# A change to a kernel

A Trainium2 kernel in raw Bass for eight cores. Each change is traced through the code before it is run; then its result is given, and at the end why.

## The kernel

This version passes the check below. Parts that the changes do not touch are left out, as marked.

~~~python
from contextlib import ExitStack
import concourse.bass as bass
from concourse import mybir
P = 128
F32 = mybir.dt.float32
F32R = mybir.dt.float32r
ALU = mybir.AluOpType
ACT = mybir.ActivationFunctionType
CORES = 8
EPS = 1e-5
C, I, F, O = range(4)
COLUMN_OF_GATE = {I: 0, F: 1, O: 2, C: 3}
def at_least(eng, sem, value):
    if value > 0:
        eng.wait_ge(sem, value)
def basis_columns(D):
    half = D // 2
    spans = [(0, half + 2)] * (half // P) + [(0, D)] + [(half, D)] * (half // P - 1)
    starts = [sum(b - a for a, b in spans[:r]) for r in range(len(spans) + 1)]
    return spans, starts
def build(nc, x, w, u, gate_bias, spectrum, spectrum_edge, basis_hi, basis_lo, ffn_bias, blocks_of, out):
    T, B, D = x.shape
    H = u.shape[0]
    KC = D // P
    HALF = D // 2
    assert B == P and D == H == 512 and KC == 4
    SPANS, STARTS = basis_columns(D)
    def gates_of(t):
        return [C, I, O] if t == 0 else [C, I, F, O]
    X_ORDER = [(0, C), (1, C), (0, I), (1, I), (0, O), (1, O), (1, F)]
    X_ORDER += [(t, g) for t in range(2, T) for g in gates_of(t)]
    def x_count(t, g):
        return X_ORDER.index((t, g)) + 1
    def h_count(t, g):
        return 4 * (t - 1) + g + 1
    def last_x_part(t):
        return max(x_count(t, g) for g in gates_of(t))
    def bank_of(t, g):
        return {C: F, I: Y_BANK, O: X2_BANK}[g] if t == 0 else g
    def read_before(t, g):
        if t < 2:
            return (C, 1) if (t, g) == (1, F) else None
        return g, t - 1 if g == F else t
    def seed_count(t, g):
        assert t > 0
        return t
    W_GATES = [C, I, O, F]
    U_GATES = [C, I, F, O]
    WEIGHTS = [("w", g) for g in W_GATES] + [("u", g) for g in U_GATES]
    def pieces(load):
        if load == WEIGHTS[0]:
            return [slice(k, k + 1) for k in range(KC)]
        return [slice(0, 2), slice(2, 4)]
    def split_count(load, piece):
        return sum(len(pieces(l)) for l in WEIGHTS[:WEIGHTS.index(load)]) + piece + 1
    ALL_SPLIT = split_count(WEIGHTS[-1], len(pieces(WEIGHTS[-1])) - 1)
    LATE = 5
    EARLY_Y = 3
    H_BANK, X_BANK, X2_BANK, Y_BANK = 4, 5, 6, 7
    with ExitStack() as ctx:
        def sb(name, shape, dt=F32, where=ctx):
            return where.enter_context(nc.sbuf_tensor(name, shape, dt))
        def sem(name):
            return ctx.enter_context(nc.semaphore(name))
        def raw_and_rounded(name, shape, where=ctx):
            with ExitStack() as loading_raw:
                raw = sb(name + "_raw", shape, F32, loading_raw)
            return raw, sb(name, shape, F32R, where)
        psum = ctx.enter_context(nc.psum_tensor("psum", [P, 8, 512], F32))
        SPREAD_ORDER = (C, I, O, F)
        SPREAD_BANK = {C: F, I: Y_BANK, O: X2_BANK, F: H_BANK}
        M_BANKS = (X_BANK, X2_BANK, Y_BANK, H_BANK)
# ... lines 73 to 75 left out
        def statistics(name):
            return (sb(name + "_bn", [P, T, 6]), sb(name + "_mv", [P, T, 2]), sb(name + "_ve", [P, T, 1]),
                    sb(name + "_rstd", [P, T, 1]))
# ... lines 79 to 82 left out
        y_offset = sb("y_offset", [P, T, 2])
        X_FIRST, X2_RING, Y_RING = 4, 3, 2
        x_tile = sb("x_tile", [P, X_FIRST, D])
        left_hi = [sb(f"left_hi{i}", [P, KC, P], F32R) for i in range(2)]
        left_lo = [sb(f"left_lo{i}", [P, KC, P], F32R) for i in range(2)]
        gate_io = sb("gate_io", [P, H])
        gate_c = sb("gate_c", [P, H])
        gate_f = sb("gate_f", [P, H])
        c_state = sb("c_state", [P, H])
        h_tile = sb("h_tile", [P, H])
        blank_hi = left_lo[1]
        xn = sb("xn", [P, D])
        bias_all = sb("bias_all", [P, 4, H])
        with ExitStack() as loading:
            bias_row = sb("bias_row", [4, H], F32, loading)
            bias_hi = sb("bias_hi", [4, H], F32R, loading)
            bias_lo = sb("bias_lo", [4, H], F32R, loading)
            pick = sb("pick", [4, 4, P], F32R, loading)
        with ExitStack() as folding_rows:
            stage = [sb(f"stage{r}", [P, KC, 512], F32, folding_rows) for r in range(2)]
            real_sum = sb("real_sum", [P, D], F32, folding_rows)
            edge = sb("edge", [P, 2, D], F32, folding_rows)
        with ExitStack() as making_g:
            g_hi = sb("g_hi", [P, KC, D], F32R, making_g)
            g_lo = [sb(f"g_lo{j}", [P, D], F32R, making_g) for j in range(KC)]
            m_sin = sb("m_sin", [P, 2, HALF], F32, making_g)
        xn2 = sb("xn2", [P, D])
        x2 = sb("x2", [P, D])
        x2_hi = [sb(f"x2_hi{i}", [P, KC, P], F32R) for i in range(X2_RING)]
        x2_lo = [sb(f"x2_lo{i}", [P, KC, P], F32R) for i in range(X2_RING)]
        y_tile = sb("y_tile", [P, Y_RING, D])
        ffn_bias_all = sb("ffn_bias_all", [P, D])
        x_late = sb("x_late", [P, D])
        with ExitStack() as transforming:
            t_hi_raw, t_hi = raw_and_rounded("t_hi", [P, STARTS[-1]], transforming)
            t_lo_raw, t_lo = raw_and_rounded("t_lo", [P, STARTS[-1]], transforming)
        x_after = sb("x_after", [P, T - X_FIRST - 1, D])
        sb("fill_after", [P, 2 * (STARTS[-1] + 4) - (T - X_FIRST - 1) * D])
        with ExitStack() as folding:
            f_hi = sb("f_hi", [P, KC, D], F32R, folding)
            f_raw, f_lo = raw_and_rounded("f_lo", [P, KC, D], folding)
        m_hi = sb("m_hi", [P, KC, D], F32R)
        m_raw, m_lo = raw_and_rounded("m_lo", [P, KC, D])
        w_hi, w_lo, w_raw = {}, {}, {}
        with ExitStack() as input_weights:
            w_hi[C] = sb("w_hi_c", [P, KC, H], F32R, input_weights)
            w_raw[C], w_lo[C] = raw_and_rounded("w_lo_c", [P, KC, H], input_weights)
# ... lines 130 to 147 left out
        BLOCK = 32
        NB = P // BLOCK
# ... lines 150 to 153 left out
        def blocks_in(kind, t):
            return {"x": gate_f, "h": gate_io, "x2": xn2}[kind]
        landing = {"x": xn, "h": gate_c, "x2": x2}
        def turns_before(kind, t):
            return len([s for s in range(t) if (kind, s) in turned_by_dma])
# ... lines 159 to 193 left out
        f_hi_ready = sem("f_hi_ready")
        f_lo_ready = sem("f_lo_ready")
        g_done = sem("g_done")
        g_hi_ready = sem("g_hi_ready")
        g_lo_ready = sem("g_lo_ready")
        m_done = sem("m_done")
        m_sin_ready = sem("m_sin_ready")
        m_unfolded = sem("m_unfolded")
        m_hi_ready = sem("m_hi_ready")
        m_lo_ready = sem("m_lo_ready")
        x_stat, h_stat, x1_stat, y_stat = (sem(n + "_stat") for n in ("x", "h", "x1", "y"))
        x_rstd_ready, h_rstd_ready, x1_rstd_ready, y_rstd_ready = (
            sem(n + "_rstd_ready") for n in ("x", "h", "x1", "y"))
# ... lines 207 to 225 left out
        h_turned = sem("h_turned")
        h_hi_ready = sem("h_hi_ready")
        h_lo_ready = sem("h_lo_ready")
        h_shift_ready = sem("h_shift_ready")
        x1_ready = sem("x1_ready")
        xn2_ready = sem("xn2_ready")
        x2_folded = sem("x2_folded")
        x2_turned = sem("x2_turned")
        x2_hi_ready = sem("x2_hi_ready")
        x2_lo_ready = sem("x2_lo_ready")
        y_done = sem("y_done")
        y_seeded = sem("y_seeded")
        y_offset_ready = sem("y_offset_ready")
# ... lines 239 to 248 left out
        HALVES = (slice(0, HALF), slice(HALF, D))
        LATE_BANKS = (Y_BANK, H_BANK, C, I)
        def y_banks(t):
            if t == T - 1:
                return list(zip((F, O), HALVES))
            return [(LATE_BANKS[max(0, t - (T - LATE))], slice(0, D))]
        WARM_PRODUCTS = 6
        G_ORDER = (2, 0, 1, 3)
        def m_count(bank):
            return G_ORDER.index(M_BANKS.index(bank)) + 1
        CHUNK_ORDER = [r for pair in range(KC // 2) for r in (pair, pair + KC // 2)]
        def wait_loaded(eng, load, piece):
            if load == WEIGHTS[0]:
                eng.wait_ge(first_loaded[piece], 16)
            else:
                eng.wait_ge(weight_loaded[load, piece], 16)
        def flat(tile):
            return tile[:].rearrange("p k n -> p (k n)")
        def out_engine(t):
            return "dve" if t == T - 4 else "pool"
        @block.sync
        def _(sp):
            def load_x(t):
                if t > X_FIRST:
                    sp.wait_ge(m_done, KC)
                sp.dma_start(x_at[t], x[t]).then_inc(x_loaded[t], 16)
            def write_blocks(kind, t):
                if (kind, t) in turned_by_dma:
                    sp.wait_ge(blocks_ready[kind], turns_before(kind, t) + 1)
                    sp.dma_start(blocks_of[kind, t], blocks_in(kind, t)[:]).then_inc(blocks_written[kind], 16)
            def read_blocks(kind, t):
                if (kind, t) in turned_by_dma:
                    sp.wait_ge(blocks_written[kind], 16 * (turns_before(kind, t) + 1))
                    source = blocks_of[kind, t].rearrange("(i c) (p e) -> p c i e", i=NB, p=NB)
                    place = landing[kind][:].rearrange("c (i e) -> c i e", i=NB)
                    for p in range(NB):
                        sp.dma_start(place[p * BLOCK:(p + 1) * BLOCK], source[p]).then_inc(landed[kind], 16)
            def load_piece(load, n):
                ks, place = pieces(load)[n], raw_of[load[0]][load[1]]
                source = (w if load[0] == "w" else u).rearrange("(k p) n -> p k n", p=P)
                column = COLUMN_OF_GATE[load[1]] * H
                loaded = first_loaded[n] if load == WEIGHTS[0] else weight_loaded[load, n]
                sp.dma_start(place[:, ks, :], source[:, ks, column:column + H]).then_inc(loaded, 16)
            def load(load):
                for n in range(len(pieces(load))):
                    load_piece(load, n)
            def load_spectrum(r):
                sp.wait_ge(bias_spread, len(SPREAD_ORDER))
                sp.dma_start(stage[r][:], spectrum[r]).then_inc(spectrum_loaded[r], 16)
            def store(t):
                engine = out_engine(t)
                sp.wait_ge(out_ready[engine], len([s for s in range(t + 1) if out_engine(s) == engine]))
                sp.dma_start(out[t], y_at[t]).then_inc(out_stored[t], 16)
# ... lines 302 to 311 left out
            load_spectrum(0)
            sp.dma_start(edge[0:1], spectrum_edge).then_inc(edge_loaded, 16)
            load_spectrum(1)
            sp.dma_start(t_hi_raw[:], basis_hi).then_inc(basis_hi_loaded, 16)
# ... lines 316 to 358 left out
        def _(pe):
            def turn(bank, tile, turned):
                for k in range(KC):
                    mm = pe.transpose(psum[:, bank, k * P:(k + 1) * P], tile[:, k * P:(k + 1) * P], ident[:])
                mm.then_inc(turned, 1)
            def turn_first_x():
                pe.wait_ge(xn_ready, 1)
                for bank, half, turned in zip((X_BANK, X2_BANK), HALVES, (first_half_turned, x_turned)):
                    for k in range(KC // 2):
                        mm = pe.transpose(psum[:, bank, k * P:(k + 1) * P], xn[:, half][:, k * P:(k + 1) * P], ident[:])
                    mm.then_inc(turned, 1)
            def turn_x(t):
                pe.wait_ge(xn_ready, t + 1)
                at_least(pe, x_lo_ready, t)
                turn(X_BANK, xn, x_turned)
            def turn_x2(t):
                pe.wait_ge(x2_folded, 3 * (t + 1))
                at_least(pe, x2_lo_ready, t)
                turn(X2_BANK, x2, x2_turned)
            def piece_with(load, k):
                return next(n for n, ks in enumerate(pieces(load)) if ks.start <= k < ks.stop)
            def wait_split(load, k):
                pe.wait_ge(split_lo, split_count(load, piece_with(load, k)))
            def wait_split_hi(load, k):
                pe.wait_ge(split_hi, split_count(load, piece_with(load, k)))
            def add_to(bank, left, right, last=False):
                return pe.matmul(bank, left, right, start=False, stop=last, skip_group_check=True)
            def x_part(t, g):
                load, bank = ("w", g), psum[:, bank_of(t, g), :]
                first_use = t == (1 if g == F else 0)
                hi, lo = (side[0 if t == 0 else 1] for side in (left_hi, left_lo))
                if t == 0:
                    pe.wait_ge(bias_ready, SPREAD_ORDER.index(g) + 1)
                else:
                    pe.wait_ge(seeded[bank_of(t, g)], seed_count(t, g))
# ... lines 394 to 406 left out
                mm.then_inc(x_done, 1)
            def c_products(t, k, last=False):
                bank = psum[:, bank_of(t, C), :]
                hi, lo = left_hi[t], left_lo[t]
# ... lines 411 to 416 left out
            def first_c_parts():
                pe.wait_ge(bias_ready, SPREAD_ORDER.index(C) + 1)
                pe.wait_ge(first_half_hi_ready, 1)
                pe.wait_ge(x_hi_ready, 1)
# ... lines 421 to 431 left out
                spread_bias(F)
                c_products(0, 3, last=True).then_inc(x_done, 1)
                c_products(1, 3, last=True).then_inc(x_done, 1)
            def h_part(t, g):
                load, bank = ("u", g), psum[:, g, :]
                hi, lo = left_hi[0], left_lo[0]
                pe.wait_ge(h_hi_ready, t)
                for k in range(KC):
                    if t == 1:
                        wait_split_hi(load, k)
                    add_to(bank, hi[:, k, :], u_hi[g][:, k, :])
                pe.wait_ge(h_lo_ready, t)
                for k in range(KC):
                    add_to(bank, lo[:, k, :], u_hi[g][:, k, :])
                for k in range(KC):
                    if t == 1:
                        wait_split(load, k)
                    mm = add_to(bank, hi[:, k, :], u_lo[g][:, k, :], last=k == KC - 1)
                mm.then_inc(gate_done, 1)
            def basis_products(bank, hi, lo, r, start, stop):
                (a, b), s = SPANS[r], STARTS[r]
                right_hi = t_hi[:, s:s + b - a]
                c = HALF if r == OPENING else a
                pe.matmul(bank[:, a:b], hi, right_hi, start=start, stop=False)
                pe.matmul(bank[:, c:b], hi, t_lo[:, s + c - a:s + b - a], start=False, stop=False)
                return pe.matmul(bank[:, a:b], lo, right_hi, start=False, stop=stop)
            OPENING = KC // 2
            def g_chunks(j, chunks):
                columns = slice(j * P, (j + 1) * P)
                for r in chunks:
                    pe.wait_ge(f_lo_ready, CHUNK_ORDER.index(r) + 1)
                    mm = basis_products(psum[:, M_BANKS[j], :], f_hi[:, r, columns], f_lo[:, r, columns], r,
                                        r == OPENING, r == KC - 1)
                return mm
            def m_chunks(d, chunks):
                columns = slice(d * P, (d + 1) * P)
                for r in chunks:
                    pe.wait_ge(g_lo_ready, max(G_ORDER.index(r), G_ORDER.index(d)) + 1)
                    mm = basis_products(psum[:, M_BANKS[d], :], g_hi[:, r, columns], g_lo[r][:, columns], r,
                                        r == OPENING, r == KC - 1)
                return mm
            def feed_forward(t):
                hi, lo = x2_hi_at[t], x2_lo_at[t]
                if t == 0:
                    pe.wait_ge(m_lo_ready, KC)
                pe.wait_ge(x2_hi_ready, t + 1)
                for n, (bank_index, columns) in enumerate(y_banks(t)):
                    pe.wait_ge(y_seeded, t + n + 1)
                    bank = psum[:, bank_index, columns]
                    for k in range(KC):
                        add_to(bank, hi[:, k, :], m_hi[:, k, columns])
                        add_to(bank, hi[:, k, :], m_lo[:, k, columns])
                    pe.wait_ge(x2_lo_ready, t + 1)
                    for k in range(KC):
                        mm = add_to(bank, lo[:, k, :], m_hi[:, k, columns], last=k == KC - 1)
                    mm.then_inc(y_done, 1)
            def blank_products(bank):
                return pe.matmul(psum[:, bank, :], blank_hi[:, 0, :], flat(blank_hi), start=True, stop=True)
            def fill(products, bank):
                for _ in range(products):
                    blank_products(bank)
            def spread_bias(g):
                bank, row = psum[:, SPREAD_BANK[g], :], pick[:, COLUMN_OF_GATE[g], :]
                pe.matmul(bank, row, bias_hi[:], start=True, stop=False)
                pe.matmul(bank, row, bias_lo[:], start=False, stop=True).then_inc(bias_spread, 1)
            def turn_h0():
                pe.wait_ge(h_ready, 1)
                pe.wait_ge(bias_ready, SPREAD_ORDER.index(F) + 1)
                turn(H_BANK, h_tile, h_turned)
            def make_g():
                pe.wait_ge(t_hi_ready, 1)
                pe.wait_ge(t_lo_ready, 1)
                for j in G_ORDER:
                    g_chunks(j, (OPENING, 0))
                for j in G_ORDER:
                    g_chunks(j, (1, KC - 1)).then_inc(g_done, 1)
            def make_m():
                for pair in (G_ORDER[:2], G_ORDER[2:]):
                    for d in pair:
                        m_chunks(d, (OPENING, 0))
                    for d in pair:
                        m_chunks(d, (1, KC - 1)).then_inc(m_done, 1)
# ... lines 514 to 554 left out
        def wait_turned(eng, kind, t):
            if (kind, t) in turned_by_dma:
                eng.wait_ge(landed[kind], NB * 16 * (turns_before(kind, t) + 1))
            else:
                turned = {"x": x_turned, "x2": x2_turned, "h": h_turned}[kind]
                eng.wait_ge(turned, len([s for s in range(t + 1) if (kind, s) not in turned_by_dma]))
        def operand_views(operand, kind, t):
# ... lines 562 to 567 left out
            return flat(operand), psum[:, bank, :]
        def lo_views(lo, hi, kind, t):
            lo_view, turned_view = operand_views(lo, kind, t)
            hi_view, _ = operand_views(hi, kind, t)
            return lo_view, turned_view, hi_view.bitcast(F32)
        @block.scalar
        def _(act):
            def weight_hi(load, piece):
                wait_loaded(act, load, piece)
                ks, (kind, g) = pieces(load)[piece], load
                act.copy(hi_of[kind][g][:, ks, :], raw_of[kind][g][:, ks, :]).then_inc(split_hi, 1)
            def weights_hi(load):
                for piece in range(len(pieces(load))):
                    weight_hi(load, piece)
            def first_x_hi():
                operand, turned = operand_views(left_hi[0], "x", 0)
                act.wait_ge(first_half_turned, 1)
                act.copy(operand[:, 0], turned[:, 0]).then_inc(first_half_hi_ready, 1)
                act.wait_ge(x_turned, 1)
                act.copy(operand[:, 1], turned[:, 1]).then_inc(x_hi_ready, 1)
            def x_hi(t):
                wait_turned(act, "x", t)
                if t >= 2:
                    act.wait_ge(x_done, last_x_part(t - 1))
                act.copy(*operand_views(left_hi[1], "x", t)).then_inc(x_hi_ready, 1)
            def h_hi(t):
                wait_turned(act, "h", t)
                if t == 0:
                    act.wait_ge(x_done, x_count(0, O))
                else:
                    act.wait_ge(gate_done, h_count(t, O))
                act.copy(*operand_views(left_hi[0], "h", t)).then_inc(h_hi_ready, 1)
            def gate(t, g):
                if t == 0:
# ... lines 602 to 616 left out
            def seed(t, g):
                if t < T:
                    if t == 1:
                        act.wait_ge(bias_ready, SPREAD_ORDER.index(g) + 1)
                    if read_before(t, g):
                        act.wait_ge(gate_read[read_before(t, g)[0]], read_before(t, g)[1])
                    else:
                        act.wait_ge(banks_opened, 1)
                    act.copy(psum[:, bank_of(t, g), :], bias_all[:, g, :]).then_inc(seeded[bank_of(t, g)], 1)
            def keep_bias(g):
                act.wait_ge(bias_spread, SPREAD_ORDER.index(g) + 1)
                act.copy(bias_all[:, g, :], psum[:, SPREAD_BANK[g], :]).then_inc(bias_ready, 1)
            def seed_y(t, n=0):
                bank, columns = y_banks(t)[n]
                if t == 0:
                    act.wait_ge(ffn_bias_loaded, 16)
                if t == 0 or bank == H_BANK:
                    act.wait_ge(m_unfolded, 3 * m_count(bank))
                    act.wait_ge(m_sin_ready, m_count(bank))
                elif bank == Y_BANK:
                    act.wait_ge(y_normed, t)
                else:
                    act.wait_ge(gate_read[bank], T - 1 if bank == F else T)
                act.copy(psum[:, bank, columns], ffn_bias_all[:, columns]).then_inc(y_seeded, 1)
            def tanh_c(t):
                act.wait_ge(c_ready, t + 1)
                act.activation(gate_c[:], c_state[:], ACT.Tanh).then_inc(tanh_c_ready, 1)
            def edge_row():
                act.wait_ge(edge_loaded, 16)
                act.wait_ge(rows_differed, 2)
                act.copy(stage[0][0:1, 1:3, :], edge[0:1]).then_inc(edge_placed, 1)
            def f_hi_part(n):
                act.wait_ge(cols_folded, 3 * (n + 1))
                act.copy(f_hi[:, CHUNK_ORDER[n], :], f_raw[:, CHUNK_ORDER[n], :]).then_inc(f_hi_ready, 1)
            def g_hi_part(j):
                act.wait_ge(g_done, G_ORDER.index(j) + 1)
                act.activation(g_hi[:, j, :], psum[:, M_BANKS[j], :], ACT.Copy, scale=1.0 / D
                               ).then_inc(g_hi_ready, 1)
            def m_sin_part(n):
                act.wait_ge(m_done, n + 1)
                at_least(act, m_unfolded, 3 * (n - 1))
                act.copy(m_sin[:, n % 2, :], psum[:, M_BANKS[G_ORDER[n]], HALF:D]).then_inc(m_sin_ready, 1)
            def m_hi_part(n):
                act.wait_ge(m_unfolded, 3 * (n + 1))
                act.copy(m_hi[:, G_ORDER[n], :], m_raw[:, G_ORDER[n], :]).then_inc(m_hi_ready, 1)
            def y_norm(t):
                act.wait_ge(y_offset_ready, 2 * (t + 1))
                if Y_RING <= t < T - LATE:
                    act.wait_ge(out_stored[t - Y_RING], 16)
                act.activation(y_at[t], psum[:, y_banks(t)[0][0], :], ACT.Identity,
                               bias=y_offset[:, t, 0:1], scale=y_offset[:, t, 1:2]).then_inc(y_normed, 1)
            def x1_unshift():
                t = T - 1
                act.wait_ge(xn2_ready, T)
                act.wait_ge(minus_shift_ready, 1)
                act.activation(x_at[t], x_at[t], ACT.Identity, bias=minus_shift[:]).then_inc(x1_unshifted, 1)
            def x2_hi_part(t):
                wait_turned(act, "x2", t)
                if X2_RING <= t < T - LATE_X2:
                    act.wait_ge(y_done, t - X2_RING + 1)
                act.copy(*operand_views(x2_hi_at[t], "x2", t)).then_inc(x2_hi_ready, 1)
            act.dma_start(bias_row[:], gate_bias.rearrange("(g n) -> g n", g=4)).then_inc(bias_loaded, 16)
            act.wait_ge(minus_half_ready, 1)
            act.activation(warm[:], minus_half[:], ACT.Sigmoid).then_inc(warm_ready, 1)
            act.wait_ge(bias_loaded, 16)
            act.copy(bias_hi[:], bias_row[:]).then_inc(bias_hi_ready, 1)
            keep_bias(C)
            first_x_hi()
# ... lines 685 to 710 left out
            for t in range(1, T):
# ... lines 712 to 744 left out
                if t == 1:
                    act.wait_ge(basis_hi_loaded, 16)
                    act.copy(t_hi[:], t_hi_raw[:]).then_inc(t_hi_ready, 1)
                    act.wait_ge(basis_lo_loaded, 16)
                    act.copy(t_lo[:], t_lo_raw[:]).then_inc(t_lo_ready, 1)
                if t < T - 1:
                    h_hi(t)
                if t == 1:
                    edge_row()
                    f_hi_part(0)
                    f_hi_part(1)
                if t == 2:
                    m_sin_part(0)
                    for n in range(KC):
                        if n + 1 < KC:
                            m_sin_part(n + 1)
                        m_hi_part(n)
            for t in range(T - LATE + 1, T - 1):
                seed_y(t)
            for n in range(len(HALVES)):
                seed_y(T - 1, n)
            x2_hi_part(T - 1)
# ... lines 767 to 774 left out
        def _(dve):
            def stats(kind, t, tile, stat):
                bn, mv, ve, _ = kind
                dve.bn_stats(bn[:, t, :], tile).then_inc(stat, 1)
                dve.wait_ge(stat, 3 * t + 1)
                dve.bn_aggr(mv[:, t, :], bn[:, t, :]).then_inc(stat, 1)
                dve.wait_ge(stat, 3 * t + 2)
                dve.tensor_scalar_add(ve[:, t, :], mv[:, t, 1:2], EPS).then_inc(stat, 1)
            def normalize(kind, t, out_tile, in_tile, rstd_ready):
                _, mv, _, rstd = kind
                dve.wait_ge(rstd_ready, t + 1)
                return dve.tensor_scalar(out_tile, in_tile, mv[:, t, 0:1], rstd[:, t, :], ALU.subtract, ALU.mult)
            def x_stats(t):
                dve.wait_ge(x_loaded[t], 16)
                stats(x_st, t, x_at[t], x_stat)
            def turn_blocks(kind, t):
                if (kind, t) in turned_by_dma:
                    if kind == "x":
                        dve.wait_ge(xn_ready, t + 1)
                        dve.wait_ge(c_ready, t - 1)
                    if kind == "h":
                        dve.wait_ge(h_ready, t + 1)
                    if kind == "x2":
                        dve.wait_ge(x2_folded, 3 * (t + 1))
                    dve.transpose(blocks_in(kind, t)[:], tile_of[kind][:].rearrange("b (k p c) -> b p k c", k=KC, p=NB)
                                  ).then_inc(blocks_ready[kind], 1)
            def wait_tile_free(kind, t, turned, lo_ready):
                if t > 0 and (kind, t - 1) in turned_by_dma:
                    if landing[kind] is tile_of[kind]:
                        dve.wait_ge(lo_ready, t)
                    else:
                        dve.wait_ge(blocks_ready[kind], turns_before(kind, t))
                elif t > 0:
                    dve.wait_ge(turned, t)
            def x_norm(t):
                wait_tile_free("x", t, x_turned, x_lo_ready)
                normalize(x_st, t, xn[:], x_at[t], x_rstd_ready).then_inc(xn_ready, 1)
            def x_lo(t):
                side = 0 if t == 0 else 1
                if t == 0:
                    dve.wait_ge(first_half_hi_ready, 1)
                dve.wait_ge(x_hi_ready, t + 1)
                dve.tensor_sub(*lo_views(left_lo[side], left_hi[side], "x", t)).then_inc(x_lo_ready, 1)
            def h_lo(t):
                dve.wait_ge(h_hi_ready, t + 1)
                dve.tensor_sub(*lo_views(left_lo[0], left_hi[0], "h", t)).then_inc(h_lo_ready, 1)
            def weight_lo(load, piece):
                ks, (kind, g) = pieces(load)[piece], load
                dve.wait_ge(split_hi, split_count(load, piece))
                dve.tensor_sub(lo_of[kind][g][:, ks, :], raw_of[kind][g][:, ks, :],
                               hi_of[kind][g].bitcast(F32)[:, ks, :]).then_inc(split_lo, 1)
            def weights_lo(load):
                for piece in range(len(pieces(load))):
                    weight_lo(load, piece)
# ... lines 829 to 843 left out
            def cell_h(t):
                dve.wait_ge(tanh_c_ready, t + 1)
                dve.wait_ge(gate_read[O], t + 1)
                wait_tile_free("h", t, h_turned, h_lo_ready)
                at_least(dve, x1_ready, t)
                dve.tensor_mul(h_tile[:], gate_io[:], gate_c[:]).then_inc(h_ready, 1)
            def h_stats(t):
                dve.wait_ge(h_ready, t + 1)
                stats(h_st, t, h_tile[:], h_stat)
# ... lines 853 to 860 left out
            def x2_part(t):
                x2_norm(t)
                x2_fold(t)
            def x2_norm(t):
                if t == 0:
                    dve.wait_ge(m_done, KC)
                at_least(dve, x2_folded, 3 * t)
                at_least(dve, blocks_written["x2"], 16 * turns_before("x2", t))
                normalize(x1_st, t, xn2[:], x_at[t], x1_rstd_ready).then_inc(xn2_ready, 1)
            def x2_fold(t):
                dve.wait_ge(xn2_ready, t + 1)
                wait_tile_free("x2", t, x2_turned, x2_lo_ready)
                dve.tensor_copy(x2[:, 0:D:HALF], xn2[:, 0:D:HALF]).then_inc(x2_folded, 1)
                dve.tensor_add(x2[:, 1:HALF], xn2[:, 1:HALF], xn2[:, D - 1:HALF:-1]).then_inc(x2_folded, 1)
                dve.tensor_sub(x2[:, HALF + 1:D], xn2[:, 1:HALF], xn2[:, D - 1:HALF:-1]).then_inc(x2_folded, 1)
            def x2_lo_part(t):
                dve.wait_ge(x2_hi_ready, t + 1)
                dve.tensor_sub(*lo_views(x2_lo_at[t], x2_hi_at[t], "x2", t)).then_inc(x2_lo_ready, 1)
            def y_bn(t):
                dve.wait_ge(y_done, t + 1)
                dve.bn_stats(y_st[0][:, t, :], psum[:, y_banks(t)[0][0], :]).then_inc(y_summed, 1)
            def y_aggregate(t):
                dve.wait_ge(y_summed, t + 1)
                dve.bn_aggr(y_st[1][:, t, :], y_st[0][:, t, :]).then_inc(y_aggregated, 1)
            def y_add_eps(t):
                dve.wait_ge(y_aggregated, t + 1)
                dve.tensor_scalar_add(y_st[2][:, t, :], y_st[1][:, t, 1:2], EPS).then_inc(y_stat, 1)
            def y_stats(t):
                y_bn(t)
                y_aggregate(t)
                y_add_eps(t)
# ... lines 892 to 898 left out
            def take_from_residual(t):
                dve.wait_ge(y_normed, t + 1)
                dve.tensor_sub(y_at[t], x_at[t], y_at[t]).then_inc(out_ready["dve"], 1)
            def y_last_bn_part(n):
                bank, half = y_banks(T - 1)[n]
                dve.wait_ge(y_done, T + n)
                dve.bn_stats(y_last_bn[:, n, :], psum[:, bank, half]).then_inc(y_summed, 1)
            def y_last_norm():
                t, (_, mv, _, r) = T - 1, y_st
# ... lines 908 to 920 left out
            def fold_rows(r):
                real, real_back, imag, imag_back = (stage[r][:, n, :] for n in range(KC))
                dve.wait_ge(spectrum_loaded[r], 16)
                if r > 0:
                    dve.wait_ge(cols_folded, 3)
                dve.tensor_add(real_sum[:], real, real_back).then_inc(rows_summed, 1)
                dve.tensor_sub(real_back, real_back, real).then_inc(rows_differed, 1)
                dve.wait_ge(rows_summed, 2 * r + 1)
                dve.wait_ge(rows_differed, 2 * r + 1)
                dve.tensor_add(real, imag, imag_back).then_inc(rows_summed, 1)
                dve.tensor_sub(imag, imag, imag_back).then_inc(rows_differed, 1)
            def fold_columns(n):
                r = n // 2
# ... lines 934 to 936 left out
                else:
                    dve.wait_ge(rows_differed, 2 * (r + 1))
                    if r == 0:
                        dve.wait_ge(edge_placed, 1)
                    even, odd = stage[r][:, 2, :], stage[r][:, 1, :]
                f = f_raw[:, CHUNK_ORDER[n], :]
                dve.tensor_copy(f[:, 0:D:HALF], even[:, 0:D:HALF]).then_inc(cols_folded, 1)
                dve.tensor_add(f[:, 1:HALF], even[:, 1:HALF], even[:, D - 1:HALF:-1]).then_inc(cols_folded, 1)
                dve.tensor_sub(f[:, HALF + 1:D], odd[:, D - 1:HALF:-1], odd[:, 1:HALF]).then_inc(cols_folded, 1)
            def f_lo_part(n):
                r = CHUNK_ORDER[n]
                dve.wait_ge(f_hi_ready, n + 1)
                dve.tensor_sub(f_lo[:, r, :], f_raw[:, r, :], f_hi[:, r, :].bitcast(F32)).then_inc(f_lo_ready, 1)
            def g_lo_part(j):
                dve.wait_ge(g_hi_ready, G_ORDER.index(j) + 1)
                dve.scalar_tensor_tensor(out=g_lo[j][:], in0=psum[:, M_BANKS[j], :], scalar=1.0 / D,
                                         in1=g_hi[:, j, :].bitcast(F32), op0=ALU.mult, op1=ALU.subtract
                                         ).then_inc(g_lo_ready, 1)
            def m_unfold(n):
                bank, m, sine = psum[:, M_BANKS[G_ORDER[n]], :], m_raw[:, G_ORDER[n], :], m_sin[:, n % 2, :]
                dve.wait_ge(m_done, n + 1)
                dve.wait_ge(m_sin_ready, n + 1)
                dve.tensor_copy(m[:, 0:D:HALF], bank[:, 0:D:HALF]).then_inc(m_unfolded, 1)
                dve.tensor_add(m[:, 1:HALF], bank[:, 1:HALF], sine[:, 1:HALF]).then_inc(m_unfolded, 1)
                dve.tensor_sub(m[:, D - 1:HALF:-1], bank[:, 1:HALF], sine[:, 1:HALF]).then_inc(m_unfolded, 1)
            def m_lo_part(n):
                d = G_ORDER[n]
                dve.wait_ge(m_hi_ready, n + 1)
                dve.tensor_sub(m_lo[:, d, :], m_raw[:, d, :], m_hi[:, d, :].bitcast(F32)).then_inc(m_lo_ready, 1)
            dve.memset(blank_hi.bitcast(F32)[:], 0.0).then_inc(blank_ready, 1)
            x_stats(0)
# ... lines 968 to 1087 left out
        def _(pool):
            def rstd(kind, t, stat, ready, steps=3):
                _, _, ve, r = kind
                pool.wait_ge(stat, steps * (t + 1))
                pool.tensor_tensor(r[:, t, :], ve[:, t, :], minus_half[:], ALU.pow).then_inc(ready, 1)
            def rstd_x(t):
                rstd(x_st, t, x_stat, x_rstd_ready)
            def rstd_h(t):
                rstd(h_st, t, h_stat, h_rstd_ready)
                pool.wait_ge(h_rstd_ready, t + 1)
                pool.tensor_tensor(h_shift[:, t, :], h_st[1][:, t, 0:1], h_st[3][:, t, :], ALU.mult
                                   ).then_inc(h_shift_ready, 1)
            def rstd_x1(t):
                rstd(x1_st, t, x1_stat, x1_rstd_ready)
            def rstd_y(t):
                rstd(y_st, t, y_stat, y_rstd_ready, steps=1)
            def y_offsets(t):
                _, mv, _, r = y_st
                pool.wait_ge(y_rstd_ready, t + 1)
                pool.tensor_tensor(y_offset[:, t, 0:1], mv[:, t, 0:1], r[:, t, :], ALU.mult).then_inc(y_mean_scaled, 1)
                pool.tensor_scalar(y_offset[:, t, 1:2], r[:, t, :], -1.0, None, ALU.mult).then_inc(y_offset_ready, 1)
                pool.wait_ge(y_mean_scaled, 1)
                pool.tensor_tensor(y_offset[:, t, 0:1], y_offset[:, t, 0:1], h_shift[:, t, :], ALU.add
                                   ).then_inc(y_offset_ready, 1)
            def take_from_residual(t):
                pool.wait_ge(y_normed, t + 1)
                pool.tensor_tensor(y_at[t], x_at[t], y_at[t], ALU.subtract).then_inc(out_ready["pool"], 1)
# ... lines 1115 to 1142 left out
            rstd_y(T - 2)
            y_offsets(T - 2)
            rstd_y(T - 1)
            take_from_residual(T - 2)
def _fourier_basis(n):
    import numpy as np
    half = n // 2
    index = np.outer(np.arange(n), np.arange(n))
    full = np.zeros((n, n))
    full[:half + 1, :half + 1] = np.cos(2.0 * np.pi * (index[:half + 1, :half + 1] % n) / n)
    full[half + 1:, half + 1:] = np.sin(2.0 * np.pi * (index[1:half, 1:half] % n) / n)
    spans, _ = basis_columns(n)
    table = np.concatenate([full[r * P:(r + 1) * P, a:b] for r, (a, b) in enumerate(spans)], axis=1)
    def twelve_bits(a):
        fraction, exponent = np.frexp(a)
        return np.ldexp(np.round(fraction * 2.0 ** 12) / 2.0 ** 12, exponent).astype(np.float32)
    high = twelve_bits(table)
    return high, twelve_bits(table - high)
def _spectrum_layout(real, imag):
    import numpy as np
    half = real.shape[0] // 2
    def mirrored(a):
        return np.concatenate([np.zeros_like(a[:1]), a[:half:-1]])
    parts = np.stack([real[:half], mirrored(real), imag[:half], mirrored(imag)], axis=1)
    return np.ascontiguousarray(parts.reshape(half // P, P, 4, real.shape[1]))
def kernel(**inputs):
    import numpy as np
    import concourse.bacc as bacc
    from concourse.bass_utils import run_bass_kernel_spmd
    x = np.asarray(inputs["L0_attn_input_seq"])
    real, imag = np.asarray(inputs["L0_ffn_w_freq_real"]), np.asarray(inputs["L0_ffn_w_freq_imag"])
    half = real.shape[0] // 2
    basis_hi, basis_lo = _fourier_basis(real.shape[0])
    shared = {
        "w": inputs["L0_attn_w"],
        "u": inputs["L0_attn_u"],
        "gate_bias": inputs["L0_attn_bias"],
        "spectrum": _spectrum_layout(real, imag),
        "spectrum_edge": np.stack([imag[half], real[half]])[None],
        "basis_hi": basis_hi,
        "basis_lo": basis_lo,
        "ffn_bias": inputs["L0_ffn_bias"],
    }
    shared = {n: np.ascontiguousarray(a) for n, a in shared.items()}
    rows = x.shape[1] // CORES
    in_maps = [{"x": np.ascontiguousarray(x[:, c * rows:(c + 1) * rows, :]), **shared} for c in range(CORES)]
    nc = bacc.Bacc("TRN2", target_bir_lowering=False, num_devices=CORES, dynamic_dma_scratch_size=4096)
    args = [nc.dram_tensor(n, a.shape, mybir.dt.from_np(a.dtype), kind="ExternalInput").ap()
            for n, a in in_maps[0].items()]
    args.append({(kind, t): nc.dram_tensor(f"blocks_{kind}{t}", [P, x.shape[2]], F32, kind="Internal").ap()
                 for kind in ("x", "h", "x2") for t in range(x.shape[0])})
    args.append(nc.dram_tensor("out", in_maps[0]["x"].shape, F32, kind="ExternalOutput").ap())
    build(nc, *args)
    results = run_bass_kernel_spmd(nc, in_maps, core_ids=list(range(CORES))).results
    return np.concatenate([r["out"] for r in results], axis=1)
~~~

## The check

Each version is built for the chip and then run in the instruction-level simulator with its race detector on. The run must end, and the outputs must be finite and agree with the reference within bounds. A version can fail by a data race, a semaphore race, a deadlock, NaN or inf, wrong values, a read of memory that it has not written, or a refusal by the build. The simulator fills memory that was never written with NaN and refuses most reads of bytes that still belong to an earlier tile. The race detector takes semaphore waits and drains, with what follows from them, as order. Queue order serves between TensorE's matmuls and transposes, except in the row-tile case below; on another engine it does not order a compute instruction's write after an earlier compute instruction's read, whatever the distance. It also counts as data races, when nothing orders them, two engines on one PSUM bank and 32-partition quadrant, reads included; two matmuls from different row tiles of one tiling mode into one bank and quadrant; and two Pool instructions in which different Q7 cores both read or both write the same 16 partitions, the cores being counted from each operand's start partition. A wait on an engine's compute instruction covers its earlier compute instructions. Most reads of SBUF or PSUM bytes last written under another tensor's name are refused, padding included.

## Change 1, to the kernel above

~~~diff
--- before.py
+++ after.py
@@ -14,8 +14,8 @@
     if value > 0:
         eng.wait_ge(sem, value)
 def basis_columns(D):
-    half = D // 2
-    spans = [(0, half + 2)] * (half // P) + [(0, D)] + [(half, D)] * (half // P - 1)
+    assert D == 4 * P
+    spans = [(P, 2 * P + 2), (0, P), (P, 3 * P), (3 * P, D)]
     starts = [sum(b - a for a, b in spans[:r]) for r in range(len(spans) + 1)]
     return spans, starts
 def build(nc, x, w, u, gate_bias, spectrum, spectrum_edge, basis_hi, basis_lo, ffn_bias, blocks_of, out):
@@ -92,6 +92,7 @@
         h_tile = sb("h_tile", [P, H])
         blank_hi = left_lo[1]
         xn = sb("xn", [P, D])
+        halves = sb("halves", [P, 2, HALF + 2])
         bias_all = sb("bias_all", [P, 4, H])
         with ExitStack() as loading:
             bias_row = sb("bias_row", [4, H], F32, loading)
@@ -105,7 +106,7 @@
         with ExitStack() as making_g:
             g_hi = sb("g_hi", [P, KC, D], F32R, making_g)
             g_lo = [sb(f"g_lo{j}", [P, D], F32R, making_g) for j in range(KC)]
-            m_sin = sb("m_sin", [P, 2, HALF], F32, making_g)
+            m_second = sb("m_second", [P, 2, HALF], F32, making_g)
         xn2 = sb("xn2", [P, D])
         x2 = sb("x2", [P, D])
         x2_hi = [sb(f"x2_hi{i}", [P, KC, P], F32R) for i in range(X2_RING)]
@@ -117,7 +118,6 @@
             t_hi_raw, t_hi = raw_and_rounded("t_hi", [P, STARTS[-1]], transforming)
             t_lo_raw, t_lo = raw_and_rounded("t_lo", [P, STARTS[-1]], transforming)
         x_after = sb("x_after", [P, T - X_FIRST - 1, D])
-        sb("fill_after", [P, 2 * (STARTS[-1] + 4) - (T - X_FIRST - 1) * D])
         with ExitStack() as folding:
             f_hi = sb("f_hi", [P, KC, D], F32R, folding)
             f_raw, f_lo = raw_and_rounded("f_lo", [P, KC, D], folding)
@@ -197,7 +197,8 @@
         g_hi_ready = sem("g_hi_ready")
         g_lo_ready = sem("g_lo_ready")
         m_done = sem("m_done")
-        m_sin_ready = sem("m_sin_ready")
+        m_second_ready = sem("m_second_ready")
+        m_halved = sem("m_halved")
         m_unfolded = sem("m_unfolded")
         m_hi_ready = sem("m_hi_ready")
         m_lo_ready = sem("m_lo_ready")
@@ -229,6 +230,7 @@
         h_shift_ready = sem("h_shift_ready")
         x1_ready = sem("x1_ready")
         xn2_ready = sem("xn2_ready")
+        x2_halved = sem("x2_halved")
         x2_folded = sem("x2_folded")
         x2_turned = sem("x2_turned")
         x2_hi_ready = sem("x2_hi_ready")
@@ -262,6 +264,9 @@
                 eng.wait_ge(first_loaded[piece], 16)
             else:
                 eng.wait_ge(weight_loaded[load, piece], 16)
+        def by_quarter(row):
+            quarters = row.rearrange("p (a b n) -> p a b n", a=2, b=2)
+            return quarters[:, :, 1, :], quarters[:, :, 0, :]
         def flat(tile):
             return tile[:].rearrange("p k n -> p (k n)")
         def out_engine(t):
@@ -372,7 +377,7 @@
                 at_least(pe, x_lo_ready, t)
                 turn(X_BANK, xn, x_turned)
             def turn_x2(t):
-                pe.wait_ge(x2_folded, 3 * (t + 1))
+                pe.wait_ge(x2_folded, 2 * (t + 1))
                 at_least(pe, x2_lo_ready, t)
                 turn(X2_BANK, x2, x2_turned)
             def piece_with(load, k):
@@ -452,23 +457,24 @@
                 (a, b), s = SPANS[r], STARTS[r]
                 right_hi = t_hi[:, s:s + b - a]
                 c = HALF if r == OPENING else a
-                pe.matmul(bank[:, a:b], hi, right_hi, start=start, stop=False)
-                pe.matmul(bank[:, c:b], hi, t_lo[:, s + c - a:s + b - a], start=False, stop=False)
-                return pe.matmul(bank[:, a:b], lo, right_hi, start=False, stop=stop)
+                pe.matmul(bank[:, a:b], hi, right_hi, start=start, stop=False, skip_group_check=True)
+                pe.matmul(bank[:, c:b], hi, t_lo[:, s + c - a:s + b - a], start=False, stop=False,
+                          skip_group_check=True)
+                return pe.matmul(bank[:, a:b], lo, right_hi, start=False, stop=stop, skip_group_check=True)
             OPENING = KC // 2
             def g_chunks(j, chunks):
                 columns = slice(j * P, (j + 1) * P)
                 for r in chunks:
                     pe.wait_ge(f_lo_ready, CHUNK_ORDER.index(r) + 1)
                     mm = basis_products(psum[:, M_BANKS[j], :], f_hi[:, r, columns], f_lo[:, r, columns], r,
-                                        r == OPENING, r == KC - 1)
+                                        r != 0, r != OPENING)
                 return mm
             def m_chunks(d, chunks):
                 columns = slice(d * P, (d + 1) * P)
                 for r in chunks:
                     pe.wait_ge(g_lo_ready, max(G_ORDER.index(r), G_ORDER.index(d)) + 1)
                     mm = basis_products(psum[:, M_BANKS[d], :], g_hi[:, r, columns], g_lo[r][:, columns], r,
-                                        r == OPENING, r == KC - 1)
+                                        r != 0, r != OPENING)
                 return mm
             def feed_forward(t):
                 hi, lo = x2_hi_at[t], x2_lo_at[t]
@@ -632,7 +638,7 @@
                     act.wait_ge(ffn_bias_loaded, 16)
                 if t == 0 or bank == H_BANK:
                     act.wait_ge(m_unfolded, 3 * m_count(bank))
-                    act.wait_ge(m_sin_ready, m_count(bank))
+                    act.wait_ge(m_second_ready, m_count(bank))
                 elif bank == Y_BANK:
                     act.wait_ge(y_normed, t)
                 else:
@@ -652,10 +658,11 @@
                 act.wait_ge(g_done, G_ORDER.index(j) + 1)
                 act.activation(g_hi[:, j, :], psum[:, M_BANKS[j], :], ACT.Copy, scale=1.0 / D
                                ).then_inc(g_hi_ready, 1)
-            def m_sin_part(n):
+            def m_second_part(n):
                 act.wait_ge(m_done, n + 1)
-                at_least(act, m_unfolded, 3 * (n - 1))
-                act.copy(m_sin[:, n % 2, :], psum[:, M_BANKS[G_ORDER[n]], HALF:D]).then_inc(m_sin_ready, 1)
+                at_least(act, m_halved, 3 * (n - 1))
+                _, second = by_quarter(psum[:, M_BANKS[G_ORDER[n]], :])
+                act.copy(m_second[:, n % 2, :].rearrange("p (a n) -> p a n", a=2), second).then_inc(m_second_ready, 1)
             def m_hi_part(n):
                 act.wait_ge(m_unfolded, 3 * (n + 1))
                 act.copy(m_hi[:, G_ORDER[n], :], m_raw[:, G_ORDER[n], :]).then_inc(m_hi_ready, 1)
@@ -754,10 +761,10 @@
                     f_hi_part(0)
                     f_hi_part(1)
                 if t == 2:
-                    m_sin_part(0)
+                    m_second_part(0)
                     for n in range(KC):
                         if n + 1 < KC:
-                            m_sin_part(n + 1)
+                            m_second_part(n + 1)
                         m_hi_part(n)
             for t in range(T - LATE + 1, T - 1):
                 seed_y(t)
@@ -795,7 +802,7 @@
                     if kind == "h":
                         dve.wait_ge(h_ready, t + 1)
                     if kind == "x2":
-                        dve.wait_ge(x2_folded, 3 * (t + 1))
+                        dve.wait_ge(x2_folded, 2 * (t + 1))
                     dve.transpose(blocks_in(kind, t)[:], tile_of[kind][:].rearrange("b (k p c) -> b p k c", k=KC, p=NB)
                                   ).then_inc(blocks_ready[kind], 1)
             def wait_tile_free(kind, t, turned, lo_ready):
@@ -864,15 +871,24 @@
             def x2_norm(t):
                 if t == 0:
                     dve.wait_ge(m_done, KC)
-                at_least(dve, x2_folded, 3 * t)
+                at_least(dve, x2_folded, 2 * t)
                 at_least(dve, blocks_written["x2"], 16 * turns_before("x2", t))
                 normalize(x1_st, t, xn2[:], x_at[t], x1_rstd_ready).then_inc(xn2_ready, 1)
             def x2_fold(t):
                 dve.wait_ge(xn2_ready, t + 1)
+                if t == 0:
+                    dve.wait_ge(m_unfolded, 3 * KC)
+                dve.tensor_copy(halves[:, :, 0:HALF + 1:HALF], xn2[:, 0:D:P].rearrange("p (i h) -> p h i", h=2)
+                                ).then_inc(x2_halved, 1)
+                dve.tensor_add(halves[:, 0, 1:HALF], xn2[:, 1:HALF], xn2[:, D - 1:HALF:-1]).then_inc(x2_halved, 1)
+                dve.tensor_sub(halves[:, 1, 1:HALF], xn2[:, 1:HALF], xn2[:, D - 1:HALF:-1]).then_inc(x2_halved, 1)
+                dve.wait_ge(x2_halved, 4 * t + 1)
+                dve.tensor_scalar_mul(halves[:, 1, HALF:HALF + 1], xn2[:, 3 * P:3 * P + 1], -1.0).then_inc(x2_halved, 1)
+                dve.wait_ge(x2_halved, 4 * (t + 1))
                 wait_tile_free("x2", t, x2_turned, x2_lo_ready)
-                dve.tensor_copy(x2[:, 0:D:HALF], xn2[:, 0:D:HALF]).then_inc(x2_folded, 1)
-                dve.tensor_add(x2[:, 1:HALF], xn2[:, 1:HALF], xn2[:, D - 1:HALF:-1]).then_inc(x2_folded, 1)
-                dve.tensor_sub(x2[:, HALF + 1:D], xn2[:, 1:HALF], xn2[:, D - 1:HALF:-1]).then_inc(x2_folded, 1)
+                sums, differences = by_quarter(x2[:])
+                dve.tensor_add(sums, halves[:, :, 0:P], halves[:, :, HALF:P:-1]).then_inc(x2_folded, 1)
+                dve.tensor_sub(differences, halves[:, :, 0:P], halves[:, :, HALF:P:-1]).then_inc(x2_folded, 1)
             def x2_lo_part(t):
                 dve.wait_ge(x2_hi_ready, t + 1)
                 dve.tensor_sub(*lo_views(x2_lo_at[t], x2_hi_at[t], "x2", t)).then_inc(x2_lo_ready, 1)
@@ -953,12 +969,18 @@
                                          in1=g_hi[:, j, :].bitcast(F32), op0=ALU.mult, op1=ALU.subtract
                                          ).then_inc(g_lo_ready, 1)
             def m_unfold(n):
-                bank, m, sine = psum[:, M_BANKS[G_ORDER[n]], :], m_raw[:, G_ORDER[n], :], m_sin[:, n % 2, :]
+                bank, m = psum[:, M_BANKS[G_ORDER[n]], :], m_raw[:, G_ORDER[n], :]
+                first, second = by_quarter(bank)[0], m_second[:, n % 2, :].rearrange("p (a n) -> p a n", a=2)
                 dve.wait_ge(m_done, n + 1)
-                dve.wait_ge(m_sin_ready, n + 1)
-                dve.tensor_copy(m[:, 0:D:HALF], bank[:, 0:D:HALF]).then_inc(m_unfolded, 1)
-                dve.tensor_add(m[:, 1:HALF], bank[:, 1:HALF], sine[:, 1:HALF]).then_inc(m_unfolded, 1)
-                dve.tensor_sub(m[:, D - 1:HALF:-1], bank[:, 1:HALF], sine[:, 1:HALF]).then_inc(m_unfolded, 1)
+                at_least(dve, m_unfolded, 3 * n)
+                dve.tensor_copy(halves[:, :, P], bank[:, HALF:D:P]).then_inc(m_halved, 1)
+                dve.wait_ge(m_second_ready, n + 1)
+                dve.tensor_add(halves[:, :, 0:P], first, second).then_inc(m_halved, 1)
+                dve.tensor_sub(halves[:, :, HALF:P:-1], first, second).then_inc(m_halved, 1)
+                dve.wait_ge(m_halved, 3 * (n + 1))
+                dve.tensor_copy(m[:, 0:D:HALF], halves[:, 0, 0:HALF + 1:HALF]).then_inc(m_unfolded, 1)
+                dve.tensor_add(m[:, 1:HALF], halves[:, 0, 1:HALF], halves[:, 1, 1:HALF]).then_inc(m_unfolded, 1)
+                dve.tensor_sub(m[:, D - 1:HALF:-1], halves[:, 0, 1:HALF], halves[:, 1, 1:HALF]).then_inc(m_unfolded, 1)
             def m_lo_part(n):
                 d = G_ORDER[n]
                 dve.wait_ge(m_hi_ready, n + 1)
@@ -1146,11 +1168,24 @@
             take_from_residual(T - 2)
 def _fourier_basis(n):
     import numpy as np
-    half = n // 2
-    index = np.outer(np.arange(n), np.arange(n))
+    quarter = n // 4
+    even, odd = 2 * np.arange(quarter), 2 * np.arange(quarter) + 1
+    slot = np.arange(quarter)
+    turn = 2.0 * np.pi / n
+    def cos(rows, columns):
+        return np.cos(turn * (np.outer(rows, columns) % n))
+    def sin(rows, columns):
+        return np.sin(turn * (np.outer(rows, columns) % n))
     full = np.zeros((n, n))
-    full[:half + 1, :half + 1] = np.cos(2.0 * np.pi * (index[:half + 1, :half + 1] % n) / n)
-    full[half + 1:, half + 1:] = np.sin(2.0 * np.pi * (index[1:half, 1:half] % n) / n)
+    second_cos, first_cos, first_sin, second_sin = (slice(q * quarter, (q + 1) * quarter) for q in range(4))
+    full[0:quarter, first_cos] = cos(even, slot)
+    full[0:quarter, 2 * quarter] = cos(even, [quarter])[:, 0]
+    full[quarter:2 * quarter, second_cos] = cos(odd, slot)
+    full[2 * quarter, first_cos] = cos([n // 2], slot)[0]
+    full[2 * quarter, 2 * quarter] = 1.0
+    full[2 * quarter + 1:3 * quarter, 2 * quarter + 1:3 * quarter] = sin(even[1:], slot[1:])
+    full[3 * quarter:, 3 * quarter] = sin(odd, [quarter])[:, 0]
+    full[3 * quarter:, 3 * quarter + 1:] = sin(odd, slot[1:])
     spans, _ = basis_columns(n)
     table = np.concatenate([full[r * P:(r + 1) * P, a:b] for r, (a, b) in enumerate(spans)], axis=1)
     def twelve_bits(a):
@@ -1158,27 +1193,34 @@
         return np.ldexp(np.round(fraction * 2.0 ** 12) / 2.0 ** 12, exponent).astype(np.float32)
     high = twelve_bits(table)
     return high, twelve_bits(table - high)
+def _evens_first(n):
+    import numpy as np
+    low = np.concatenate([np.arange(0, n // 2, 2), np.arange(1, n // 2, 2)])
+    return np.concatenate([low, [n // 2], n - low[:0:-1]])
 def _spectrum_layout(real, imag):
     import numpy as np
+    order = _evens_first(real.shape[0])
     half = real.shape[0] // 2
+    real, imag = real[order][:, order], imag[order][:, order]
     def mirrored(a):
         return np.concatenate([np.zeros_like(a[:1]), a[:half:-1]])
     parts = np.stack([real[:half], mirrored(real), imag[:half], mirrored(imag)], axis=1)
-    return np.ascontiguousarray(parts.reshape(half // P, P, 4, real.shape[1]))
+    edge = np.stack([imag[half], real[half]])[None]
+    return np.ascontiguousarray(parts.reshape(half // P, P, 4, real.shape[1])), edge
 def kernel(**inputs):
     import numpy as np
     import concourse.bacc as bacc
     from concourse.bass_utils import run_bass_kernel_spmd
     x = np.asarray(inputs["L0_attn_input_seq"])
     real, imag = np.asarray(inputs["L0_ffn_w_freq_real"]), np.asarray(inputs["L0_ffn_w_freq_imag"])
-    half = real.shape[0] // 2
+    spectrum, edge = _spectrum_layout(real, imag)
     basis_hi, basis_lo = _fourier_basis(real.shape[0])
     shared = {
         "w": inputs["L0_attn_w"],
         "u": inputs["L0_attn_u"],
         "gate_bias": inputs["L0_attn_bias"],
-        "spectrum": _spectrum_layout(real, imag),
-        "spectrum_edge": np.stack([imag[half], real[half]])[None],
+        "spectrum": spectrum,
+        "spectrum_edge": edge,
         "basis_hi": basis_hi,
         "basis_lo": basis_lo,
         "ffn_bias": inputs["L0_ffn_bias"],
~~~

### Trace

**Step 1, the hunks in order.**
- `basis_columns`: spans become (128,258), (0,128), (128,384), (384,512). Starts are 0, 130, 258, 514, and the total is 642.
- New SBUF tensor `halves` [P,2,258]. `m_sin` is renamed `m_second` with the same bytes. `fill_after` is removed.
- Semaphores: `m_sin_ready` becomes `m_second_ready`; `m_halved` and `x2_halved` are new. `x2_folded` counts 2 per t instead of 3.
- `by_quarter` is a new view.
- `basis_products`, `g_chunks`, `m_chunks`: group checks are skipped, start is `r != 0`, stop is `r != OPENING`.
- ACT: `seed_y` waits on the new name, and `m_second_part` copies quarters 0 and 2 of an M bank.
- DVE: `x2_fold` and `m_unfold` go through `halves`, each in two levels.
- Host: new basis table, evens-first permutation, edge rows taken after permuting.

**Step 2, basis and spans.** Chunk 0 (even cosines) is nonzero in columns 128..256, inside (128,258). Chunk 1 (odd cosines) fills 0..127. Chunk 2 holds frequency 256 and the even sines, in columns 128..383. Chunk 3 fills 384..511. No entry is cut off. The low table skipped for r=2, columns 128..255, is row 256 only, cos(256·slot·2π/512) = ±1, which is exact in 12 bits.

**Step 3, permutation.** `_evens_first` gives position 512-k the value n - low[k], so the host's reversal `a[:half:-1]` for the row fold and the reversals `[D - 1:HALF:-1]` in the column fold still pair a frequency with its mirror. Chunk 2 slot j is frequency 2j and chunk 3 slot j is 2j+1, as the sine rows assume.

**Step 4, `x2_fold` values.** `xn2[:, 0:D:P]` gives columns 0, 128, 256, 384, so halves[0,0]=x0, halves[0,256]=x256, halves[1,0]=x128, and halves[1,256]=x384, which is then replaced by -x384. Sums at j=0 are x0+x256 and x128-x384; differences at j=0 are x0-x256 and x128+x384. Quarters 1 and 3 get sums, 0 and 2 differences. This matches first_cos, second_sin, second_cos and first_sin, slot 0 of quarters 2 and 3 being the quarter point. The rewrite of halves[1,256] waits for `x2_halved` 4t+1, and the reads wait for 4(t+1). The next t writes `halves` only after `xn2_ready` t+1, and `x2_norm(t)` waits for `x2_folded` 2t, so the old reads are over.

**Step 5, `m_unfold` values.** halves[0] becomes even+odd cosines below 128 and even-odd above; halves[1] becomes odd+even sines and odd-even above. Position 128 comes from columns 256 and 384. halves[1,0] holds a meaningless sum, but the last operations read from index 1. The values are right.

**Step 6, space.** `t_hi` and `t_lo` now take 2·642·4 = 5136 bytes. `x_after` takes (T-5)·2048. Does `f_hi`, placed after `x_after`, overlap `t_lo`? For T=8, `x_after` is 6144 bytes and covers it; T=7 would not. T is not printed, though EARLY_Y + LATE = 8 suggests 8. Space shrinks by more than the 2064 bytes of `halves`. Left open on T, with no sign of trouble.

**Step 7, accumulation inside G and M.** For each bank the order is r = 2, 0, then 1, 3. r=2 starts and writes 128..383, and r=0 adds within 128..257, where the bits are set. r=1 starts, which clears the bank's bits but no data, and writes 0..127; its two later products add there. r=3 does the same at 384..511. The finished data in 128..383 stays. The sums are right.

**Step 8, the bits left behind.** After r=3, only columns 384..511 of an M bank have their written bit set. Who needs the others? `seed_y(0)` copies `ffn_bias_all` into Y_BANK by ACT, and `feed_forward(0)` uses `start=False`. The Trainium skill's PSUM page states that ScalarE writes do not set bits, and that a matmul without the start flag overwrites where the bit is clear. So columns 0..383 of y(0) lose the bias; H_BANK meets the same at t = T-4, since `seed_y` there waits only on the M work. In the old code r=2 spanned (0,D) and was the only start, so all bits stayed set. Lines 514 to 554 of the PE program are left out, and the values of the bias are not printed; with a zero bias the loss would not show. On the printed lines this is a wrong-value fault, conditional on a nonzero bias.

**Step 9, bank sharing in `m_unfold`.** The DVE lines are `dve.wait_ge(m_done, n + 1)`, `at_least(dve, m_unfolded, 3 * n)`, then `dve.tensor_copy(halves[:, :, P], bank[:, HALF:D:P])`, and only after that `dve.wait_ge(m_second_ready, n + 1)`. The ACT lines are `act.wait_ge(m_done, n + 1)`, `at_least(act, m_halved, 3 * (n - 1))`, then a copy out of the same bank. Does anything order the two reads for n=0? The bank is `M_BANKS[G_ORDER[0]]` = M_BANKS[2] = Y_BANK, all 128 partitions. DVE needs m_done ≥ 1 and m_unfolded ≥ 0; ACT needs m_done ≥ 1 and m_halved ≥ -3, which is no wait at all. Both are released by the same PE increment.

Could an omitted DVE wait cover ACT's read? It would have to wait on an ACT instruction at or after `m_second_part(0)`. ACT then runs `m_second_part(1)` and `m_hi_part(0)`; the latter needs m_unfolded 3, which `m_unfold(0)` itself provides. The only earlier signal is `m_second_ready`, and its printed DVE wait stands after the copy. In the other direction ACT waits on no `m_halved` count before part 0. The old code waited for `m_sin_ready` before every DVE read of the bank; that order is now gone for the first copy.

The PSUM page counts two engines reading one bank and quadrant as a collision, disjoint columns included, and the check counts it as a data race.

**Step 10, remaining trips and semaphores.** For n=1, ACT part 1 is issued right after part 0, while DVE needs m_unfolded 3; unless `m_lo_part(0)` runs first in the omitted loop, that pair is open too. m_second slot reuse: part n waits for m_halved 3(n-1), which covers both reads of trip n-2. `x2_fold` at t=0 waits for m_unfolded 12, so `halves` is free of its M use. No wait cycle appears: the ACT copy never needs the DVE copy of the same trip.

**Step 11, operands.** `tensor_add(halves[:, :, 0:P], first, second)` takes one PSUM and one SBUF input, within the PSUM page's limit for VectorE. Every view steps partitions by one row.

**Step 12, weighing.** The unordered reads of Y_BANK by ACT and DVE in trip n=0 hold on every schedule and come before `feed_forward(0)`. The lost bias comes later and depends on the bias. The forecast is a data race on a PSUM bank.

Verdict before the run: it fails with a data race (chance of passing: 4 in 100).

### Result

The version failed with a data race.

~~~text
PsumBankConflict: PSUM bank conflict (core 0): Activation READ(psum) and the earlier DVE READ(psum) both use PSUM bank 7, partitions 0-31, and nothing orders them: the earlier instruction is DVE instruction #111 and engine Activation is only synchronized with DVE instructions through #97.
Prior Instruction I-2121 : DVE TensorCopy wait:S[m_done]>=1 out=[dt.float32@halves_set+128:[[516, 128], [258, 2]]] in=[dt.float32@psum_set+3840:[[4096, 128], [128, 2]]]  update:S[m_halved]++1
Current Instruction I-1668 : ACT TensorCopy wait:S[m_done]>=1 out=[dt.float32@m_second_set:[[512, 128], [1, 256]]] in=[dt.float32@psum_set+3584:[[4096, 128], [256, 2], [1, 128]]]  update:S[m_second_ready]++1
~~~

## Trying a fix

Step 9 found this race: at n=0, I-2121 and I-1668 read bank 7 after `m_done` 1 alone. The wait on `m_second_ready` must precede the DVE copy for every n. Step 8's lost written bits come from `r != 0` and are mended too: only OPENING should start.

~~~diff
--- before.py
+++ after.py
@@ -468,5 +468,5 @@
                     pe.wait_ge(f_lo_ready, CHUNK_ORDER.index(r) + 1)
                     mm = basis_products(psum[:, M_BANKS[j], :], f_hi[:, r, columns], f_lo[:, r, columns], r,
-                                        r != 0, r != OPENING)
+                                        r == OPENING, r != OPENING)
                 return mm
             def m_chunks(d, chunks):
@@ -475,5 +475,5 @@
                     pe.wait_ge(g_lo_ready, max(G_ORDER.index(r), G_ORDER.index(d)) + 1)
                     mm = basis_products(psum[:, M_BANKS[d], :], g_hi[:, r, columns], g_lo[r][:, columns], r,
-                                        r != 0, r != OPENING)
+                                        r == OPENING, r != OPENING)
                 return mm
             def feed_forward(t):
@@ -974,6 +974,6 @@
                 dve.wait_ge(m_done, n + 1)
                 at_least(dve, m_unfolded, 3 * n)
+                dve.wait_ge(m_second_ready, n + 1)
                 dve.tensor_copy(halves[:, :, P], bank[:, HALF:D:P]).then_inc(m_halved, 1)
-                dve.wait_ge(m_second_ready, n + 1)
                 dve.tensor_add(halves[:, :, 0:P], first, second).then_inc(m_halved, 1)
                 dve.tensor_sub(halves[:, :, HALF:P:-1], first, second).then_inc(m_halved, 1)
~~~

Each DVE read of an M bank now follows ACT's copy, which waits only for earlier trips, so no cycle arises. With one start per bank, chunks 1 and 3 meet cleared bits, overwrite, and leave all 512 columns set for the bias seeds. The risks are a left-out order that puts `x2_fold(0)` before `m_unfold`, the space total that step 6 left open, and a further race over `halves`. A pass is more likely than not. Chance of passing: 77 in 100.

The patched version passed the check.

The pass confirms that the moved wait closes the race; the patched version was not run on a chip. It cures the fault for every `n` and gives up only the overlap of DVE's first copy with ACT's read. The two start hunks follow the PSUM page's rule for written bits, but no run tested them alone, so the need for them is not proven.

## Why change 1 failed

The deciding rule is the check's, and the PSUM page states it too: two engines on one bank and quadrant conflict, read against read and disjoint columns included. Before the change, `dve.wait_ge(m_sin_ready, n + 1)` stood ahead of every DVE read of the bank in `m_unfold`. A chip would be harmed if the reads overlap, which no printed wait prevents: the PSUM page measured an error and wrong data for such reads.

The trace in hindsight. Step 9 decided it, with the right pair, bank and missing order.

Step 8's lost bias stands unconfirmed: the first run stopped at the race, and the patched version changed the starts together with the wait. Neither the bias values nor lines 514 to 554 are printed.

Step 6 guesses T as 8. Dropping `fill_after` frees 10304 - (T-5)·2048 bytes, which is 4160 at T=8 but 64 at T=10, so its claim that space shrinks by more than `halves` takes depends on T. The pass settles that the build fits. Step 10's open pair at n=1 rests on the left-out DVE loop; the moved wait orders that trip too.

To carry over. When a PSUM read or write is put ahead of a cross-engine wait, check whether that wait was also what kept the two engines' accesses to one bank and quadrant apart. Work out the first trip, where counted waits fall to zero or below.
